# A change to a kernel

A Trainium2 kernel in raw Bass. Each change is traced through the code before it is run; then its result is given, and at the end why.

## The inputs

The reference program's inputs, by name, type and shape:

~~~text
x: float32 [8, 128, 512]
ctx_4096: float32 [8, 128, 512]
mask_BxSxS2_bk0: bool [8, 128, 128]
L0_attn_q_codes: int32 [512, 4096]
L0_attn_q_scales: float32 [4, 4096]
L0_attn_k_codes: int32 [512, 1024]
L0_attn_k_scales: float32 [4, 1024]
L0_attn_v_codes: int32 [512, 1024]
L0_attn_v_scales: float32 [4, 1024]
L0_attn_o_codes: int32 [4096, 512]
L0_attn_o_scales: float32 [32, 512]
L0_xattn_position_bias: float32 [32, 128, 128]
L0_xattn_ln_weight: float32 [512]
L0_xattn_w_q: float32 [4096, 512]
L0_xattn_w_k: float32 [4096, 512]
L0_xattn_w_v: float32 [4096, 512]
L0_xattn_w_out: float32 [512, 4096]
L0_ffn_gate_w: float32 [8, 512]
L0_ffn_lora_A: float32 [8, 64, 512]
L0_ffn_lora_B: float32 [8, 512, 64]
L1_attn_Wq: float32 [512, 512]
L1_attn_Wk: float32 [512, 128]
L1_attn_Wv: float32 [512, 128]
L1_attn_Wo: float32 [512, 512]
L1_xattn_Wq: float32 [512, 4096]
L1_xattn_bq: float32 [4096]
L1_xattn_Wkv: float32 [512, 2048]
L1_xattn_bkv: float32 [2048]
L1_xattn_Wo: float32 [4096, 512]
L1_xattn_bo: float32 [512]
L1_ffn_weight: float32 [512, 512]
L1_ffn_bias: float32 [512]
L1_ffn_lora_A: float32 [3, 16, 512]
L1_ffn_lora_B: float32 [3, 512, 16]
L1_ffn_lora_start_indices: int32 [4]
~~~

## The kernel

This version passes the check below. Parts that the changes do not touch are left out, as marked.

~~~python
import copy
from contextlib import ExitStack
import numpy as np
import concourse.bass as bass
from concourse import mybir
F32 = mybir.dt.float32
F32R = mybir.dt.float32r
I32 = mybir.dt.int32
U8 = mybir.dt.uint8
ALU = mybir.AluOpType
ACT = mybir.ActivationFunctionType
AX = mybir.AxisListType
# ... lines 13 to 18 left out
HALF = 4
TOK = HALF * S
# ... lines 21 to 26 left out
    return pe.matmul(out, stationary(LO), moving(HI), start=False, stop=last, skip_group_check=True)
def wait_count(eng, sem, count):
    if isinstance(count, int) and count <= 0:
        return
    eng.wait_ge(sem, count)
class Semaphores:
    def __init__(self, nc):
        self.nc, self.handles = nc, []
    def new(self, name):
        self.handles.append(self.nc.alloc_semaphore(name=name))
        return self.handles[-1]
    def clear(self):
        self.nc.clear_and_free_semaphores(self.handles)
        self.handles = []
        self.nc.all_engine_barrier()
def as_f32(ap):
    return ap.bitcast(F32)
class Moments:
    def __init__(self, ctx, nc, x):
        self.x = x
        self.stats = ctx.enter_context(nc.sbuf_tensor("moments_stats", [128, B, 6], F32))
        self.mean_var = ctx.enter_context(nc.sbuf_tensor("moments_mean_var", [128, B, 2], F32))
    def begin(self, sems, name):
        self.measured = sems.new(f"{name}_measured")
    def again(self, sems, name):
        other = copy.copy(self)
        other.begin(sems, name + "_again")
        return other
    def measure(self, dve, b, x_added, count):
        dve.wait_ge(x_added, count)
        dve.bn_stats(self.stats[:, b, :], self.x[:, b, :]).then_inc(self.measured, 1)
    def aggregate(self, dve, batches):
        for b in batches:
            dve.wait_ge(self.measured, b + 1)
            last = dve.bn_aggr(self.mean_var[:, b, :], self.stats[:, b, :])
        return last
class Norm:
    def __init__(self, ctx, sems, nc, name, moments, xT, scratch, banks, ident, rms_weight=None, rms_loaded=None):
        self.nc, self.moments, self.x, self.xT, self.scratch, self.banks, self.ident = nc, moments, moments.x, xT, scratch, banks, ident
        self.rms_weight, self.rms_loaded = rms_weight, rms_loaded
        self.factors = 1 if rms_weight is None else 2
        def small(n, shape):
            return ctx.enter_context(nc.sbuf_tensor(f"{name}_{n}", shape, F32))
        def sem(n):
            return sems.new(f"{name}_{n}")
        self.mean_var = moments.mean_var
        self.radicand = small("radicand", [128, self.factors, B])
        self.minus_half = small("minus_half", [128, self.factors, B])
        self.factor = small("factor", [128, self.factors, B])
        if rms_weight is not None:
            self.one_plus = small("one_plus", [128, B])
            self.mean_rstd = small("mean_rstd", [128, B])
            self.update_ready = sem("update_ready")
        self.moments_ready = sem("moments_ready")
        self.var_ready = sem("var_ready")
        self.radicand_ready = sem("radicand_ready") if rms_weight is not None else self.var_ready
        self.half_set = sem("half_set")
        self.factor_ready = sem("factor_ready")
        self.normed = sem("normed")
        self.transposed = sem("transposed")
        self.hi_ready = sem("xt_hi_ready")
        self.ready = sem("xt_ready")
    def statistics(self, dve, x_ready=None):
        for h in range(2):
            if x_ready is not None:
                for b in range(h * HALF, (h + 1) * HALF):
                    self.moments.measure(dve, b, x_ready[b], 16)
                self.moments.aggregate(dve, range(h * HALF, (h + 1) * HALF)).then_inc(self.moments_ready, 1)
                dve.wait_ge(self.moments_ready, h + 1)
            some = slice(h * HALF, (h + 1) * HALF)
            var, var_eps = self.mean_var[:, some, 1], self.radicand[:, 0, some]
            dve.tensor_scalar(var_eps, var, EPS, None, ALU.add).then_inc(self.var_ready, 1)
            if self.rms_weight is not None:
# ... lines 100 to 106 stand in the diff
            if b < B:
                if b % HALF == 0:
                    dve.wait_ge(self.factor_ready, b // HALF + 1)
                if b >= 2:
                    dve.wait_ge(self.transposed, b - 1)
                dve.tensor_scalar(self.scratch[:, b % 2, :], self.x[:, b, :], self.mean_var[:, b, 0:1],
                                  self.factor[:, self.factors - 1, b:b + 1], ALU.subtract, ALU.mult)\
# ... lines 114 to 119 stand in the diff
        dve.wait_ge(self.hi_ready, b + 1)
        if self.rms_weight is None:
            dve.tensor_tensor(self.xT[:, LO, :, tokens], bank, as_f32(self.xT[:, HI, :, tokens]), ALU.subtract)\
               .then_inc(self.ready, 1)
        else:
            for k in range(KT):
                last = dve.scalar_tensor_tensor(self.xT[:, LO, k, tokens], bank[:, k, :],
                                                self.rms_weight[:, k:k + 1],
                                                as_f32(self.xT[:, HI, k, tokens]), ALU.mult, ALU.subtract)
            last.then_inc(self.ready, 1)
    def update_x(self, dve):
        rstd = self.factor[:, 0, :]
        dve.tensor_scalar(self.one_plus[:], rstd, 1.0, None, ALU.add)
        dve.tensor_tensor(self.mean_rstd[:], self.mean_var[:, :, 0], rstd, ALU.mult).then_inc(self.update_ready, 1)
        dve.wait_ge(self.update_ready, 1)
        for b in range(B):
            last = dve.tensor_scalar(self.x[:, b, :], self.x[:, b, :], self.one_plus[:, b:b + 1],
                                     self.mean_rstd[:, b:b + 1], ALU.mult, ALU.subtract)
        last.then_inc(self.update_ready, 1)
        dve.wait_ge(self.update_ready, 2)
    def gpsimd(self, pool):
        pool.memset(self.minus_half[:], -0.5).then_inc(self.half_set, 1)
        pool.wait_ge(self.half_set, 1)
        for h in range(2):
            some = slice(h * HALF, (h + 1) * HALF)
            pool.wait_ge(self.radicand_ready, h + 1)
            pool.tensor_tensor(self.factor[:, :, some], self.radicand[:, :, some], self.minus_half[:, :, some],
                               ALU.pow).then_inc(self.factor_ready, 1)
    def tensor(self, pe, batches=range(B)):
        for b in batches:
            pe.wait_ge(self.normed, b + 1)
            if b >= 2:
                pe.wait_ge(self.ready, b - 1)
            for k in range(KT):
                last = pe.transpose(self.banks[:, b % 2, k * 128:(k + 1) * 128],
                                    self.scratch[:, b % 2, k * 128:(k + 1) * 128], self.ident[:])
            last.then_inc(self.transposed, 1)
    def scalar(self, act, batches=range(B)):
        if self.rms_weight is not None and batches[0] == 0:
            act.wait_ge(self.rms_loaded, 16)
        for b in batches:
            act.wait_ge(self.transposed, b + 1)
            bank = self.banks[:, b % 2, :].rearrange("p (k t) -> p k t", k=KT)
            tokens = slice(b * S, (b + 1) * S)
            if self.rms_weight is None:
                act.activation(self.xT[:, HI, :, tokens], bank, ACT.Copy).then_inc(self.hi_ready, 1)
            else:
                for k in range(KT):
                    last = act.activation(self.xT[:, HI, k, tokens], bank[:, k, :], ACT.Copy,
                                          scale=self.rms_weight[:, k:k + 1])
                last.then_inc(self.hi_ready, 1)
class Plan:
    PER_HALF = 6
    def __init__(self, shared_kv):
        self.shared_kv = shared_kv
        if shared_kv:
            self.heads, self.kv_heads, self.unit_batches = 4, 1, 1
            self.tasks = [("q", 0), ("k", 0), ("q", 1), ("q", 2), ("q", 3), ("v", 0)]
            self.phases = [[0, 1], [2, 3], [4], [5]]
            self.splits = {1: [("q", 0), ("k", 0)], 2: [("q", 1)], 3: [("q", 2)], 4: [("q", 3), ("v", 0)],
                           5: [("o", 0)], 6: [("o", 1), ("o", 2)], 7: [("o", 3)]}
        else:
            self.heads, self.kv_heads, self.unit_batches = 2, 2, 2
            self.tasks = [("q", 0), ("k", 0), ("q", 1), ("k", 1), ("v", 0), ("v", 1)]
            self.phases = [[0, 1, 2], [3, 4, 5]]
            self.splits = {0: [("q", 0), ("k", 0), ("q", 1)], 1: [("k", 1), ("v", 0), ("v", 1)],
                           2: [("o", 0)], 3: [("o", 1)]}
        self.groups = NH // self.heads
        self.half_units = HALF // self.unit_batches
        self.group_units = 2 * self.half_units
        self.units = self.groups * self.group_units
        self.order = [c for j in sorted(self.splits) for c in self.splits[j]]
# ... lines 192 to 210 left out
def each_step(eng, plan, step):
# ... lines 212 to 215 left out
    with eng.Fori(0, plan.groups // 2 - 1) as turn:
        for odd in (1, 0):
            for j in range(plan.group_units):
                step(turn * 2 + (2 - odd), j, False, odd)
# ... lines 220 to 222 left out
def attention(nc, sems, name, plan, moments, ident, weights, source, rope=None, causal=None, pad_mask=None,
              position_bias=None, rms_weight=None, codes=False, out_bias=None,
# ... lines 225 to 229 left out
    with ExitStack() as ctx:
        def sb(n, shape, dt=F32):
            return ctx.enter_context(nc.sbuf_tensor(f"{name}_{n}", shape, dt))
        def pb(n, shape):
            return ctx.enter_context(nc.psum_tensor(f"{name}_{n}", shape, F32))
# ... lines 235 to 244 left out
        def weight(kind, i, part, odd):
            if kind == "o":
                return w_o[:, part, 1 - odd, i, :]
            return {"q": w_q, "k": w_k, "v": w_v}[kind][:, part, i, :]
        staged = sb("staged", [128, P.slots, D + (biases is not None)], I32 if codes else F32)
        qT = sb("qT", [128, 2, 2, H, TOK], F32R)
        kT = sb("kT", [128, 2, 2, NK, TOK], F32R)
        v_tok = sb("v_tok", [128, 2, 2, HALF, NK * HD], F32R)
# ... lines 253 to 266 left out
        norm = Norm(ctx, sems, nc, f"{name}_norm", moments, xT, scratch, out_bank, ident, rms_cols, rms_loaded)
# ... lines 268 to 295 left out
        if codes:
# ... lines 297 to 322 left out
        if source is not None:
            if pad_mask is not None:
                context_ring = vT + [pad_add[:, h * HALF:(h + 1) * HALF, :].rearrange("p b k -> p (b k)")
# ... lines 326 to 343 left out
        def splits_at(g, j, fixed):
            for kind, i in P.splits.get(j, []):
                of = g + 1
                if fixed and not 0 <= of < P.groups:
                    continue
                yield kind, i, P.chunk_number((kind, i), g), P.chunk_slot((kind, i)), of
        def first_splits():
            for j in sorted(P.splits):
                if j < P.first_step:
                    for kind, i in P.splits[j]:
                        yield kind, i, P.chunk_number((kind, i), -1), P.chunk_slot((kind, i)), 0
# ... lines 355 to 376 left out
        def _(sp):
            def load(kind, i, number, slot, of):
# ... lines 379 to 384 left out
                if codes:
# ... lines 386 to 388 left out
            if x_dram is not None:
                for b in range(B):
                    if b == HALF:
# ... lines 392 to 397 left out
            for args in first_splits():
                load(*args)
# ... lines 400 to 418 left out
            def step(g, j, fixed, odd):
                for args in splits_at(g, j, fixed):
                    load(*args)
# ... lines 422 to 427 left out
                if fixed and g < 0 and j == P.first_step and out_bias is not None:
                    sp.wait_ge(norm.transposed, B)
# ... lines 430 to 434 left out
        def _(pe):
            if ident_dram is not None:
                pe.wait_ge(ident_loaded, 16)
            norm.tensor(pe, range(HALF))
            def step(g, j, fixed, odd):
# ... lines 440 to 460 left out
                if unit_there(s - 1, fixed):
# ... lines 462 to 464 left out
                    slot = odd if j > 0 else 1 - odd
                    pairs = P.pairs((j - 1) % UG)
                    for bi in range(BU):
                        number = (s - 1) * BU + bi
                        bank = (j - 1 + bi) % 2 if BU == 1 else bi
                        wait_count(pe, out_added, number - 1)
                        mine = [i for i, (b, h) in enumerate(pairs) if b == pairs[0][0] + bi]
                        for n, i in enumerate(mine):
                            h = pairs[i][1]
                            last = matmul3(pe, out_bank[:, bank, :], lambda p: outT[:, p, i * S:(i + 1) * S],
                                           lambda p: w_o[:, p, slot, h, :], n == 0, n == len(mine) - 1)
                        last.then_inc(out_done, 1)
                if unit_there(s, fixed):
                    wait_count(pe, probsT_ready, s + 1)
                    slot = P.half_of(j)
                    if j % UH == 0:
                        wait_count(pe, task_read, P.PER_HALF * (2 * g + slot + 1))
                    if P.shared_kv:
                        b = P.pairs(j)[0][0]
                        last = matmul3(pe, outT_bank[:], lambda p: v_tok[:, p, slot, b, :],
                                       lambda p: probsT[:, p, :], True, True)
                    else:
                        for i, (b, h) in enumerate(P.pairs(j)):
                            last = matmul3(pe, outT_bank[:, i * S:(i + 1) * S],
                                           lambda p: v_tok[:, p, slot, b, h * HD:(h + 1) * HD],
                                           lambda p: probsT[:, p, i * S:(i + 1) * S], True, True)
                    last.then_inc(attended, 1)
                for kind, i, k, half, number, slot in turns_at(g, j, fixed):
                    wait_count(pe, v_copied, P.kv_heads * half + i + 1)
                    for b in range(HALF):
                        last = pe.transpose(proj_bank[:, P.bank_of(k), b * S:(b + 1) * S],
                                            vT[i][:, b * S:(b + 1) * S], ident[:])
                    last.then_inc(projected, 1)
                for kind, i, k, half, number, slot in tasks_at(g, j, fixed):
                    bank = proj_bank[:, P.bank_of(k), :]
                    wait_count(pe, task_read, number - 2)
                    if slot == 0:
                        of = g + P.target(j)[0] // 2
                        wait_count(pe, chunk_ready, P.chunk_number((kind, i), of - 1) + 1)
                    if fixed and half < 2:
                        if k == 0:
                            pe.wait_ge(norm.ready, HALF * (half + 1))
                        if source is not None and k == 1:
                            pe.wait_ge(context_ready, KT * (half + 1))
                    src, w = {"q": (xT, w_q), "k": (kvT, w_k), "v": (kvT, w_v)}[kind]
                    for kt in range(KT):
                        last = matmul3(pe, bank, lambda p: w[:, p, i, kt * 128:(kt + 1) * 128],
                                       lambda p: src[:, p, kt, slot * TOK:(slot + 1) * TOK], kt == 0, kt == KT - 1)
                    last.then_inc(v_projected if kind == "v" else projected, 1)
                    if fixed and g < 0 and j == P.first_step and k < 2:
                        norm.tensor(pe, range(HALF + 2 * k, HALF + 2 * k + 2))
            each_step(pe, P, step)
        def v_part(part, slot, i):
            return v_tok[:, part, slot, :, i * HD:(i + 1) * HD]
        def v_bank(k):
            return proj_bank[:, P.bank_of(k), :].rearrange("p (b n) -> p b n", n=HD)
        @block.scalar
        def _(act):
            def split_high(args, cycle, odd):
                kind, i, number, slot, of = args
                if kind == "o":
                    wait_count(act, out_done, cycle * UG * BU)
                else:
                    wait_count(act, projected, last_task_use(kind, i, of))
                if codes:
                    wait_count(act, dequantized, number + 1)
                else:
                    act.wait_ge(chunk_loaded[slot], chunk_load_count(kind, i, cycle))
                raw = as_f32(staged[:, slot, 0:D]) if codes else staged[:, slot, 0:D]
                if biases is not None and kind != "o":
                    wait_count(act, task_read, last_task_use(kind, i, of))
                    act.activation(columns[kind][:, i:i + 1], staged[:, slot, D:D + 1], ACT.Copy)
                act.activation(weight(kind, i, HI, odd), raw, ACT.Copy).then_inc(chunk_hi, 1)
# ... lines 538 to 550 stand in the diff
            def tasks_high(g, j, fixed):
                for kind, i, k, half, number, slot in tasks_at(g, j, fixed):
                    bank = proj_bank[:, P.bank_of(k), :]
                    if kind in "qk":
                        out = (qT if kind == "q" else kT)[:, HI, slot, i, :]
                        if rope is not None:
                            act.wait_ge(rotated, P.qk_per_half * half + qk_place(k) + 1)
                            act.activation(out, direct[:, ring_of(k, slot), :], ACT.Copy)\
                               .then_inc(task_hi, 1)
                            continue
                        act.wait_ge(projected, number + 1)
                        done = task_hi
                    else:
                        out, done = vT[i], v_copied
                        act.wait_ge(v_projected, P.kv_heads * half + i + 1)
                        if pad_mask is not None and fixed and half == 0:
                            act.wait_ge(context_ready, 2 * KT)
                    if biases is not None:
                        act.activation(out, bank, ACT.Identity, bias=columns[kind][:, i:i + 1]).then_inc(done, 1)
                    else:
# ... lines 571 to 576 stand in the diff
                if rope is not None:
                    tasks_high(g - (j == 0), (j - 1) % UG, fixed)
                if unit_there(s + 1, fixed):
                    wait_count(act, bias_ready, s + 2)
                    scores = masked_scores if masked else score_bank[:]
                    for i in range(4):
                        last = act.activation(probs[:, i * S:(i + 1) * S], scores[:, i * S:(i + 1) * S], ACT.Exp,
                                              bias=exp_bias[:, i:i + 1], scale=scale, accum_out=exp_sum[:, i:i + 1])
                    last.then_inc(exped, 1)
                for kind, i, k, half, number, slot in turns_at(g, j, fixed):
                    act.wait_ge(projected, number + 1)
                    act.activation(v_part(HI, slot, i), v_bank(k), ACT.Copy).then_inc(task_hi, 1)
                if unit_there(s, fixed):
                    act.wait_ge(attended, s + 1)
                    wait_count(act, out_done, s * BU)
# ... lines 592 to 598 stand in the diff
        @block.vector
        def _(dve):
            def dequantize(chunks, cycle):
                for kind, i, number, slot, of in chunks:
                    dve.wait_ge(chunk_loaded[slot], chunk_load_count(kind, i, cycle))
# ... lines 604 to 612 stand in the diff
                dve.tensor_reduce(row_any[:], mask_bytes[:], AX.X, ALU.max).then_inc(mask_ready, 1)
                dve.wait_ge(mask_ready, 1)
# ... lines 615 to 620 stand in the diff
                       .then_inc(probsT_ready, 1)
                if unit_there(s + 1, fixed):
                    j1 = (j + 1) % UG
                    pairs = P.pairs(j1)
                    batch = P.half_of(j1) * HALF + pairs[0][0]
                    dve.wait_ge(scored, s + 2)
                    scores = score_bank[:].rearrange("p (i k) -> p i k", i=4)
                    out = masked_scores.rearrange("p (i k) -> p i k", i=4)
                    if causal is not None:
                        dve.tensor_tensor(out, scores, causal_add[:].unsqueeze(1).broadcast_to([128, 4, S]), ALU.add)\
                           .then_inc(biased, 1)
                        dve.wait_ge(biased, s + 2)
                        scores = out
                    if pad_mask is not None:
                        if j1 == 0:
                            dve.wait_ge(head_bias_loaded, 16 * (g + (j + 1) // UG + 1))
                        b4 = [128, BU, H, S]
                        dve.tensor_tensor(out.rearrange("p (b h) k -> p b h k", b=BU),
                                          scores.rearrange("p (b h) k -> p b h k", b=BU),
                                          head_bias[:].unsqueeze(1).broadcast_to(b4), ALU.add).then_inc(biased, 1)
                        wait_count(dve, biased, 2 * s + 3)
                        o4 = out.rearrange("p (b h) k -> p b h k", b=BU)
                        dve.tensor_tensor(o4, o4, pad_add[:, batch:batch + BU, :].unsqueeze(2).broadcast_to(b4),
                                          ALU.add).then_inc(biased, 1)
                        dve.wait_ge(biased, 2 * s + 4)
                        scores = out
                    dve.tensor_reduce(neg_max[:], scores, AX.X, ALU.max, negate=True).then_inc(row_max, 1)
                    if scale != 1.0:
                        dve.wait_ge(row_max, s + 2)
                        dve.tensor_scalar(exp_bias[:], neg_max[:], scale, None, ALU.mult).then_inc(bias_ready, 1)
                if unit_there(s - 1, fixed):
                    first = P.half_of((j - 1) % UG) * HALF + P.pairs((j - 1) % UG)[0][0]
                    for bi in range(BU):
                        bank = (j - 1 + bi) % 2 if BU == 1 else bi
                        dve.wait_ge(out_done, (s - 1) * BU + bi + 1)
                        xb = x[:, first + bi, :]
                        dve.tensor_tensor(xb, out_bank[:, bank, :], xb, ALU.add).then_inc(out_added, 1)
# ... lines 658 to 664 stand in the diff
                    dve.reciprocal(inv_sum[:], exp_sum[:]).then_inc(summed, 1)
                    if pad_mask is not None:
                        dve.wait_ge(summed, s + 2)
                        inv2 = inv_sum[:].rearrange("p (b h) -> p b h", b=BU)
                        dve.tensor_tensor(inv2, inv2, row_any[:, batch:batch + BU].unsqueeze(2)
                                          .broadcast_to([128, BU, H]), ALU.mult).then_inc(inv_ready, 1)
                    wait_count(dve, inv_ready, s + 2)
                    dve_probs = probs.rearrange("p (i k) -> p i k", i=4)
                    dve.tensor_tensor(dve_probs, dve_probs, inv_sum[:].unsqueeze(2).broadcast_to([128, 4, S]),
                                      ALU.mult).then_inc(probs_ready, 1)
                for kind, i, k, half, number, slot in turns_at(g, j, fixed):
                    dve.wait_ge(task_hi, number + 1)
                    dve.tensor_tensor(v_part(LO, slot, i), v_bank(k), as_f32(v_part(HI, slot, i)),
                                      ALU.subtract).then_inc(task_read, 1)
                if unit_there(s, fixed):
                    dve.wait_ge(outT_hi, s + 1)
                    dve.tensor_tensor(outT[:, LO, :], outT_bank[:], as_f32(outT[:, HI, :]), ALU.subtract)\
                       .then_inc(outT_ready, 1)
                for kind, i, k, half, number, slot in tasks_at(g, j, fixed):
                    bank = proj_bank[:, P.bank_of(k), :]
                    if kind in "qk" and rope is not None:
                        ring = ring_of(k, slot)
                        wait_count(dve, qk_ready, P.qk_per_half * half + qk_place(k) - 1)
                        dve.wait_ge(projected, number + 1)
                        def four(ap):
                            return ap.rearrange("p (b t) -> p b t", b=HALF)
                        for a, z, out in ((0, 128, direct), (64, 128, crossed), (0, 64, crossed)):
                            to = (a, z) if out is direct else ((a + 64) % 128, (a + 64) % 128 + 64)
                            table = cosine if out is direct else sine
                            last = dve.tensor_tensor(four(out[to[0]:to[1], ring, :]), four(bank[a:z]),
                                                     table[a:z, :].unsqueeze(1).broadcast_to([z - a, HALF, S]),
                                                     ALU.mult)
                        last.then_inc(task_read, 1)
                        continue
                    if kind == "v":
                        continue
                    dve.wait_ge(task_hi, number + 1)
                    out = qT if kind == "q" else kT
                    if biases is not None:
                        dve.scalar_tensor_tensor(out[:, LO, slot, i, :], bank, columns[kind][:, i:i + 1],
                                                 as_f32(out[:, HI, slot, i, :]), ALU.add, ALU.subtract)\
                           .then_inc(task_read, 1)
                    else:
                        dve.tensor_tensor(out[:, LO, slot, i, :], bank, as_f32(out[:, HI, slot, i, :]),
                                          ALU.subtract).then_inc(task_read, 1)
                if fixed and g < 0 and j == P.first_step and rms_weight is not None:
                    norm.update_x(dve)
                if fixed and g < 0 and j == P.first_step + 1 and pad_mask is not None:
                    set_up_mask()
                if fixed and g < 0 and j < P.first_step + 2 and out_bias is not None:
                    h = j - P.first_step
                    dve.wait_ge(out_bias_loaded, 16)
                    for b in range(h * HALF, (h + 1) * HALF):
                        last = dve.tensor_tensor(x[:, b, :], x[:, b, :], bias_o, ALU.add)
                    last.then_inc(out_biased, 1)
                    dve.wait_ge(out_biased, h + 1)
            each_step(dve, P, step)
            next_moments.aggregate(dve, range(B))
        @block.gpsimd
        def _(pool):
            def split_low(args, odd):
                kind, i, number, slot, of = args
                raw = as_f32(staged[:, slot, 0:D]) if codes else staged[:, slot, 0:D]
                wait_count(pool, chunk_hi, number + 1)
                pool.tensor_tensor(weight(kind, i, LO, odd), raw, as_f32(weight(kind, i, HI, odd)), ALU.subtract).then_inc(chunk_ready, 1)
            norm.gpsimd(pool)
            for args in first_splits():
                split_low(args, 1)
            def split_context(h):
                for n in range(h * KT, (h + 1) * KT):
                    raw, (k, tokens) = context_piece(n)
                    pool.wait_ge(context_hi, n + 1)
                    pool.tensor_tensor(kvT[:, LO, k, tokens], raw, as_f32(kvT[:, HI, k, tokens]),
                                       ALU.subtract).then_inc(context_ready, 1)
            if source is not None:
                split_context(0)
            def rotate_low(g, j, fixed):
                for kind, i, k, half, number, slot in tasks_at(g, j, fixed):
                    if kind in "qk":
                        out = qT if kind == "q" else kT
# ... lines 745 to 751 stand in the diff
                        if kind in "qk":
                            ring = ring_of(k, slot)
# ... lines 754 to 761 stand in the diff
class Splitter:
    def __init__(self, sems, nc, name):
        self.pieces = []
        self.high_done = sems.new(f"{name}_weight_hi")
        self.ready = sems.new(f"{name}_weight_ready")
    def add(self, loaded, count, raw, high, low):
        self.pieces.append((loaded, count, raw, high, low))
    def scalar(self, act, first=0, end=None):
        for loaded, count, raw, high, _ in self.pieces[first:end]:
            act.wait_ge(loaded, count)
            act.activation(high, raw, ACT.Copy).then_inc(self.high_done, 1)
    def gpsimd(self, pool, first=0, end=None):
        for n, (_, _, raw, high, low) in list(enumerate(self.pieces))[first:end]:
            pool.wait_ge(self.high_done, n + 1)
            pool.tensor_tensor(low, raw, as_f32(high), ALU.subtract).then_inc(self.ready, 1)
def expert_layer(nc, sems, moments, ident, gate_w, lora_a, lora_b):
    name, E, x = "moe", 8, moments.x
    with ExitStack() as ctx:
        def sb(n, shape, dt=F32):
            return ctx.enter_context(nc.sbuf_tensor(f"{name}_{n}", shape, dt))
        def pb(n, shape):
            return ctx.enter_context(nc.psum_tensor(f"{name}_{n}", shape, F32))
        def sem(n):
            return sems.new(f"{name}_{n}")
        xT = sb("xT", [128, 2, KT, B * S], F32R)
        scratch = sb("scratch", [128, 2, D])
        gate_raw, gate = sb("gate_raw", [128, KT, E]), sb("gate", [128, 2, KT, E], F32R)
        a_raw, a = sb("a_raw", [128, KT, D]), sb("a", [128, 2, KT, D], F32R)
        b_raw, b_w = sb("b_raw", [128, KT, D]), sb("b_w", [128, 2, KT, D], F32R)
        rank_first = sb("rank_first", [128, B, E])
        shifted, prob = sb("shifted", [128, B, E]), sb("prob", [128, B, E])
        equal, key, rest = sb("equal", [128, B, E]), sb("key", [128, B, E]), sb("rest", [128, B, E])
        chosen = [sb("chosen0", [128, B, E]), sb("chosen1", [128, B, E])]
        expert_weight = sb("expert_weight", [128, B, E])
        best = [sb("best0", [128, B]), sb("best1", [128, B])]
        top, total, inverse, best_key = (sb(n, [128, B]) for n in ("top", "total", "inverse", "best_key"))
        gateT = sb("gateT", [E, B * S])
        hidden_raw = sb("hidden_raw", [128, B, D])
        hidden = sb("hidden", [128, 2, D])
        hiddenT = sb("hiddenT", [128, 2, 2, D], F32R)
        norm_bank = pb("norm_bank", [128, 2, 512])
        gate_bank = pb("gate_bank", [128, 512])
        hidden_bank = pb("hidden_bank", [128, 2, 512])
        hiddenT_bank = pb("hiddenT_bank", [128, 512])
        y_bank = pb("y_bank", [128, 2, 512])
        norm = Norm(ctx, sems, nc, f"{name}_norm", moments, xT, scratch, norm_bank, ident)
        split = Splitter(sems, nc, name)
        loaded = [sem(f"loaded{i}") for i in range(3)]
        split.add(loaded[0], 16, gate_raw[:], gate[:, HI], gate[:, LO])
        for k in range(KT):
            split.add(loaded[1], 16, a_raw[:, k, :], a[:, HI, k, :], a[:, LO, k, :])
        for k in range(KT):
            split.add(loaded[2], 16, b_raw[:, k, :], b_w[:, HI, k, :], b_w[:, LO, k, :])
        rank_set, gated, exped, small, weighted_ready = (sem(n) for n in (
            "rank_set", "gated", "exped", "small", "weighted_ready"))
        gateT_done, gateT_copied, hidden_copied = sem("gateT_done"), sem("gateT_copied"), sem("hidden_copied")
        hidden_done, hidden_scaled, hidden_transposed = sem("hidden_done"), sem("hidden_scaled"), sem("hiddenT_done")
        hiddenT_hi, hiddenT_ready, y_done, y_added = (sem(n) for n in ("hiddenT_hi", "hiddenT_ready", "y_done", "y_added"))
        shifted_ready = sem("shifted_ready")
        moments.begin(sems, name)
        block = ctx.enter_context(nc.Block())
        @block.sync
        def _(sp):
            sp.dma_start(gate_raw[:], gate_w).then_inc(loaded[0], 16)
            sp.dma_start(a_raw[:], lora_a).then_inc(loaded[1], 16)
            sp.dma_start(b_raw[:], lora_b).then_inc(loaded[2], 16)
        @block.gpsimd
        def _(pool):
            pool.iota(rank_first[:], pattern=[[0, B], [-1, E]], base=E, channel_multiplier=0,
                      allow_small_or_imprecise_dtypes=True).then_inc(rank_set, 1)
            norm.gpsimd(pool)
            split.gpsimd(pool)
        @block.scalar
        def _(act):
            split.scalar(act, 0, 1)
            for h in range(2):
                norm.scalar(act, range(h * HALF, (h + 1) * HALF))
# ... lines 839 to 854 left out
        def _(pe):
            for h in range(2):
                norm.tensor(pe, range(h * HALF, (h + 1) * HALF))
                pe.wait_ge(split.ready, 1)
                pe.wait_ge(norm.ready, HALF * (h + 1))
# ... lines 860 to 896 left out
        def _(dve):
            norm.statistics(dve)
            norm.vector(dve)
# ... lines 900 to 953 left out
def adapter_layer(nc, sems, moments, ident, weight, bias, lora_a, lora_b, starts, out):
    name, N, R, x = "ffn", 3, 16, moments.x
    with ExitStack() as ctx:
        def sb(n, shape, dt=F32):
            return ctx.enter_context(nc.sbuf_tensor(f"{name}_{n}", shape, dt))
        def pb(n, shape):
            return ctx.enter_context(nc.psum_tensor(f"{name}_{n}", shape, F32))
# ... lines 961 to 982 left out
        norm = Norm(ctx, sems, nc, f"{name}_norm", moments, xT, scratch, norm_bank, ident)
# ... lines 984 to 1005 left out
        def _(pool):
# ... lines 1007 to 1010 left out
            norm.gpsimd(pool)
            split.gpsimd(pool)
        @block.scalar
        def _(act):
            split.scalar(act, 0, 1)
            norm.scalar(act, range(HALF))
            split.scalar(act, 1)
            norm.scalar(act, range(HALF, B))
# ... lines 1019 to 1024 left out
        def _(pe):
            norm.tensor(pe, range(HALF))
            pe.wait_ge(split.ready, 1)
            pe.wait_ge(norm.ready, HALF)
# ... lines 1029 to 1035 left out
            norm.tensor(pe, range(HALF, HALF + 2))
            down(1)
            norm.tensor(pe, range(HALF + 2, B))
            pe.wait_ge(small_loaded, 48)
            pe.wait_ge(split.ready, 1 + KT)
            pe.wait_ge(norm.ready, B)
# ... lines 1042 to 1058 left out
        def _(dve):
            norm.statistics(dve)
            norm.vector(dve)
# ... lines 1062 to 1090 left out
def small_attention(nc, sems, moments, ident, w_q_dram, w_k_dram, w_v_dram, w_o_dram, rope_q, rope_k, causal, parities, swap_dram):
# ... lines 1092 to 1096 left out
    with ExitStack() as ctx:
        def sb(n, shape, dt=F32):
            return ctx.enter_context(nc.sbuf_tensor(f"{name}_{n}", shape, dt))
        def pb(n, shape):
            return ctx.enter_context(nc.psum_tensor(f"{name}_{n}", shape, F32))
# ... lines 1102 to 1128 left out
        norm = Norm(ctx, sems, nc, f"{name}_norm", moments, xT, scratch, proj_bank, ident)
# ... lines 1130 to 1176 left out
        def _(pe):
            for h in range(2):
                norm.tensor(pe, range(h * HALF, (h + 1) * HALF))
                pe.wait_ge(split.ready, N_KV)
                pe.wait_ge(norm.ready, HALF * (h + 1))
# ... lines 1182 to 1186 left out
            for n in range(len(tasks) + 1):
# ... lines 1188 to 1202 left out
                if n == 1:
                    pe.wait_ge(vT_copied, 2)
                    for b in range(B):
                        last = pe.transpose(out_bank[:, b // HALF, (b % HALF) * 128:(b % HALF + 1) * 128],
                                            vT[:, b // HALF, (b % HALF) * S:(b % HALF + 1) * S], ident[:])
# ... lines 1208 to 1254 left out
        def _(act):
            split.scalar(act, 0, N_KV)
            norm.scalar(act)
# ... lines 1258 to 1267 left out
            for n, (kind, t, h) in enumerate(tasks):
# ... lines 1269 to 1278 left out
                if n == 1:
# ... lines 1280 to 1283 left out
                    for i in range(2):
                        for par in range(2):
                            last = act.activation(heads(v_tok[:, i * HALF:(i + 1) * HALF, par, :])[:, :, :, par, :],
                                                  heads(out_bank[:, i, :].rearrange("p (b n) -> p b n", b=HALF))
# ... lines 1288 to 1314 left out
        def _(dve):
            norm.statistics(dve)
            norm.vector(dve)
            dve.wait_ge(const_loaded, 16 * 7)
            def four(ap):
                return ap.rearrange("p (b t) -> p b t", b=HALF)
            def table(ap):
                return ap[:].unsqueeze(1).broadcast_to([128, HALF, S])
# ... lines 1323 to 1377 left out
        def _(pool):
            norm.gpsimd(pool)
# ... lines 1380 to 1392 left out
def decoder(nc, a, out):
    with ExitStack() as ctx:
        x = ctx.enter_context(nc.sbuf_tensor("x_stream", [128, B, D], F32))
        ident = ctx.enter_context(nc.sbuf_tensor("ident", [128, 128], F32))
        moments = Moments(ctx, nc, x)
        sems = Semaphores(nc)
        attention(nc, sems, "a0", Plan(shared_kv=True), moments, ident,
                  {"q": a["q0"], "k": a["k0"], "v": a["v0"], "o": a["o0"], "q_scales": a["q0_scales"],
                   "k_scales": a["k0_scales"], "v_scales": a["v0_scales"], "o_scales": a["o0_scales"]},
                  None, rope=(a["cos0"], a["sin0"]), causal=a["causal"], codes=True, scale=HD ** -0.5,
# ... lines 1403 to 1499 left out
~~~

## The check

Each version is built for the chip and then run in the instruction-level simulator with its race detector on. The run must end, and the outputs must be finite and agree with the reference within bounds. A version can fail by a data race, a semaphore race, a deadlock, NaN or inf, wrong values, a read of memory that it has not written, or a refusal by the build. The simulator fills memory that was never written with NaN and refuses most reads of bytes that still belong to an earlier tile.

## Change 1, to the kernel above

~~~diff
--- before.py
+++ after.py
@@ -100,7 +100,7 @@
                 dve.wait_ge(self.var_ready, h + 1)
                 dve.scalar_tensor_tensor(self.radicand[:, 1, some], var_eps, EPS, var, ALU.mult, ALU.add)\
                    .then_inc(self.radicand_ready, 1)
-    def vector(self, dve):
+    def vector(self, dve, after_batch=lambda b: None):
         if self.rms_weight is not None:
             dve.wait_ge(self.rms_loaded, 16)
         for b in range(B + 1):
@@ -114,6 +114,7 @@
                    .then_inc(self.normed, 1)
             if b >= 1:
                 self.vector_low(dve, b - 1)
+            after_batch(b)
     def vector_low(self, dve, b):
         bank = self.banks[:, b % 2, :].rearrange("p (k t) -> p k t", k=KT)
         tokens = slice(b * S, (b + 1) * S)
@@ -538,13 +539,17 @@
             def split_all(chunks, cycle, odd):
                 for args in chunks:
                     split_high(args, cycle, odd)
-            split_all(list(first_splits()), -1, 1)
+            if not codes:
+                split_all(list(first_splits()), -1, 1)
             def split_context(h):
                 for n in range(h * KT, (h + 1) * KT):
                     raw, (k, tokens) = context_piece(n)
                     act.wait_ge(context_loaded[n], 16)
                     act.activation(kvT[:, HI, k, tokens], raw, ACT.Copy).then_inc(context_hi, 1)
-            norm.scalar(act, range(HALF))
+            for b in range(HALF):
+                norm.scalar(act, [b])
+                if codes and b >= 1:
+                    split_all(list(first_splits())[b - 1:b], -1, 1)
             if source is not None:
                 split_context(0)
             norm.scalar(act, range(HALF, B))
@@ -571,6 +576,9 @@
                         act.activation(out, bank, ACT.Copy).then_inc(done, 1)
             def step(g, j, fixed, odd):
                 s = g * UG + j
+                before = fixed and g < 0
+                if before:
+                    split_all(list(splits_at(g, j, fixed)), g, odd)
                 if unit_there(s, fixed):
                     act.wait_ge(probs_transposed, s + 1)
                     act.activation(probsT[:, HI, :], probsT_bank[:], ACT.Copy).then_inc(probsT_hi, 1)
@@ -592,7 +600,8 @@
                     act.activation(outT[:, HI, :], outT_bank[:], ACT.Copy).then_inc(outT_hi, 1)
                 if rope is None:
                     tasks_high(g, j, fixed)
-                split_all(list(splits_at(g, j, fixed)), g, odd)
+                if not before:
+                    split_all(list(splits_at(g, j, fixed)), g, odd)
                 if late_context(g, j, fixed):
                     split_context(1)
             each_step(act, P, step)
@@ -604,9 +613,7 @@
                     dve.scalar_tensor_tensor(as_f32(staged[:, slot, :]), staged[:, slot, :], 8.0, scales[:, slot, :],
                                               ALU.subtract, ALU.mult).then_inc(dequantized, 1)
             norm.statistics(dve, x_loaded)
-            if codes:
-                dequantize(list(first_splits()), -1)
-            norm.vector(dve)
+            norm.vector(dve, lambda b: dequantize(list(first_splits())[b - 1:b] if codes and b >= 1 else [], -1))
             def set_up_mask():
                 dve.wait_ge(context_ready, 2 * KT)
                 dve.tensor_scalar(pad_add[:], mask_bytes[:], 1.0, -MASKED, ALU.subtract, ALU.mult)
@@ -615,6 +622,9 @@
             wait_count(dve, const_loaded, 16 * n_consts)
             def step(g, j, fixed, odd):
                 s = g * UG + j
+                before = fixed and g < 0
+                if codes and before:
+                    dequantize(list(splits_at(g, j, fixed)), g)
                 if unit_there(s, fixed):
                     dve.wait_ge(probsT_hi, s + 1)
                     dve.tensor_tensor(probsT[:, LO, :], probsT_bank[:], as_f32(probsT[:, HI, :]), ALU.subtract)\
@@ -658,7 +668,7 @@
                     if fixed and s - 1 >= (P.groups - 1) * UG:
                         for bi in range(BU):
                             next_moments.measure(dve, first + bi, out_added, (s - 1) * BU + bi + 1)
-                if codes:
+                if codes and not before:
                     dequantize(list(splits_at(g, j, fixed)), g)
                 if unit_there(s + 1, fixed):
                     dve.wait_ge(exped, s + 2)
@@ -745,7 +755,13 @@
                         pool.wait_ge(task_hi, number + 1)
                         pool.tensor_tensor(out[:, LO, slot, i, :], direct[:, ring_of(k, slot), :],
                                            as_f32(out[:, HI, slot, i, :]), ALU.subtract).then_inc(qk_ready, 1)
+            def split_chunks(g, j, fixed, odd):
+                for args in splits_at(g, j, fixed):
+                    split_low(args, odd)
             def step(g, j, fixed, odd):
+                before = fixed and g < 0
+                if before:
+                    split_chunks(g, j, fixed, odd)
                 if rope is not None:
                     rotate_low(g - (j == 0), (j - 1) % UG, fixed)
                     for kind, i, k, half, number, slot in tasks_at(g, j, fixed):
@@ -754,8 +770,8 @@
                             pool.wait_ge(task_read, number + 1)
                             pool.tensor_tensor(direct[:, ring, :], direct[:, ring, :], crossed[:, ring, :], ALU.add)\
                                 .then_inc(rotated, 1)
-                for args in splits_at(g, j, fixed):
-                    split_low(args, odd)
+                if not before:
+                    split_chunks(g, j, fixed, odd)
                 if late_context(g, j, fixed):
                     split_context(1)
             each_step(pool, P, step)
~~~

### Trace

**Step 1. The hunks in order.**
- `Norm.vector` gains `after_batch`, a callback run at the end of each trip b = 0..8.
- ACT preamble: with `codes`, the initial `split_all` is spread over `norm.scalar(act, [b])`, b = 0..3. It touches `staged`, the HI weights, `dequantized` and `chunk_hi`.
- ACT `step`: for `fixed and g < 0`, the splits move to the step's start.
- DVE preamble: `dequantize` of the first chunks moves from before `norm.vector` into the callback.
- DVE `step`: the dequantization moves to the start when g < 0.
- Pool `step`: `split_low` moves ahead of the rope work when g < 0.
- No allocation, shape or semaphore is added.

**Step 2. How many chunks are in `first_splits`?**
DVE takes slices `[b - 1:b]` for b = 1..8. ACT takes them only for b = 1, 2, 3, so it covers indices 0, 1, 2. A fourth chunk would be dequantized but not split in the preamble, while Pool still runs `for args in first_splits(): split_low(args, 1)`. The count depends on `P.first_step`, whose definition is left out, but the printed order constrains it.

In the shared plan UG = 8. At j = 0 PE waits `task_read` for `PER_HALF * (2 * g + slot + 1)` before attending, so the v turn must fall in step 7 or earlier. In each PE step, turns stand before tasks, and a turn waits `v_copied`, which follows the v task. The v task is therefore in step 6 at the latest. It is the fourth of `[[0, 1], [2, 3], [4], [5]]`. With one phase per step, phase 0 is in step 3. Then j < 3 gives q0, k0, q1: three chunks.

In the other plan UG = 4. The v task falls in step 2 and phase 0 in step 1, and j < 1 gives q0, k0, q1: again three. The weight order agrees: q2 is split at 3 and used at 4. This is an inference from the printed order, and it makes the ACT slices complete.

**Step 3. Does the interleaved preamble close a wait cycle?**
DVE trip 0 issues `normed` 1. Trip 1 issues `normed` 2, then `vector_low(0)` waits `hi_ready` 1. ACT batch 0 supplies that from `transposed` 1. DVE then dequantizes chunk 0.

ACT batch 1 needs `transposed` 2, available from `normed` 2. Its split of chunk 0 needs `dequantized` 1, from DVE trip 1.

DVE trip 2 waits `transposed` 1, issues `normed` 3, waits `hi_ready` 2 (already past on ACT) and dequantizes chunk 1. ACT batch 2 needs `transposed` 3. PE needs `normed` 3 and `ready` 1, both given. ACT then splits chunk 1 with `dequantized` 2.

DVE trip 3 issues `normed` 4, waits `hi_ready` 3 and dequantizes chunk 2. ACT issues `hi_ready` 3 before its split of chunk 1, so nothing loops. ACT batch 3 gives `hi_ready` 4, then waits `dequantized` 3, given by trip 3. This part closes.

**Step 4. The second half of the norm.**
DVE is still inside `norm.vector`, while PE transposes batches 4 and 5 only after the first task's matmuls. Those wait `chunk_ready` 1 and `norm.ready` 4. DVE trip 4 waits `transposed` 3, issues `normed` 5 and runs `vector_low(3)` on `hi_ready` 4, giving `ready` 4. Chunk 0 has passed DVE trip 1 and the ACT batch 1 split.

Pool reaches it after `norm.gpsimd`, whose radicands are both made in `norm.statistics`, before any batch. PE can run q0 and transpose batches 4 and 5. Trip 5 waits `transposed` 4, already reached, and issues `normed` 6. Then k0 needs `chunk_ready` 2 from chunk 1, and batches 6 and 7 follow. DVE trips 6 to 8 meet `transposed` 5 to 7 and `hi_ready` 6 to 8. The callback supplies every chunk by trip 3, before the first dependence on a task. Deadlock is not found here.

**Step 5. Are slices and arguments legal?**
`batches[0] == 0` works on `[0]`, so the rms wait is still made once before batch 0. For b = 0 the DVE conditional selects `[]`, so a slice starting at -1 is never used. Slices past the list are empty. Other `norm.vector(dve)` calls use the default callback. Without `codes` the ACT preamble keeps its order.

**Step 6. The g = -1 steps: can an earlier dequantization or split wait for later work?**
Step 3 handles q2 (number 3), step 4 q3 and v0 (4, 5), step 5 o0, step 6 o1 and o2, step 7 o3. SP issues `load` first in its step. DVE then dequantizes, ACT splits high, Pool splits low, all first in theirs. The slot wait inside `load` is left out. If it asks for an earlier chunk's `chunk_ready`, Pool has produced it in number order, from the preamble or an earlier step.

Step 4 as a case: Pool's `rotate_low` for q0 and k0 now stands behind the splits of q3 and v0, and ACT's `tasks_high` for them likewise. DVE's q1 waits `qk_ready` 1, but DVE dequantizes q3 and v0 before that wait. ACT can split, then make `task_hi`; Pool can split, then make `qk_ready`. Pool's step 3 needs `task_read` only from DVE's step 3. The order on all three engines agrees.

In step 7 DVE's dequantization passes only the scoring of unit 0. Chunk o3 does not use `scored` in any printed line. SP's left-out waits are not guessed at.

**Step 7. Could an earlier high split overwrite a weight in use?**
A projection chunk waits `projected` for `last_task_use(kind, i, of)` with of = 0. No group precedes group 0, so there is no earlier reader. An `o` chunk has cycle -1, and `wait_count` skips a nonpositive count. The first output matmuls come with unit 0, at g ≥ 0. The HI and LO regions for k1, v0, v1 or q2, q3, v0 differ in `i` or kind from those the current tasks read. No overlap follows.

**Step 8. Bias columns and same-engine reads.**
A moved split may write `columns[kind][:, i:i + 1]` before `tasks_high` reads other indices. A reader of the new column waits for its projection, which waits `chunk_ready`, from Pool, after `chunk_hi`. The `chunk_hi` activation follows the column write on ACT, whose queue the Trainium skill's PSUM page gives as strict FIFO. The path closes by semaphore rather than by adjacency.

**Step 9. In-place data and counts.**
`dequantize` writes `staged`; ACT waits `dequantized` at number + 1, and Pool waits `chunk_hi` at number + 1. DVE makes numbers 0, 1, 2 in trips 1 to 3, then 3 onward in the steps. ACT uses the same sequence. Each semaphore retains one producing engine and one increment per chunk, so no new ambiguous wait appears. PSUM accesses by the norm and tasks keep their own waits.

**Step 10. Return to the steady loop.**
`before = fixed and g < 0` short-circuits for symbolic g. For g ≥ 0 the old placement executes on ACT, DVE and Pool. Python conditions prevent duplicates: exactly one of the two calls runs (on DVE, with `codes`). Late context splitting stays after the chunk splits.

**Step 11. Weighing.**
No race or cycle was found. The riskiest new access is ACT's read of a `staged` chunk amid the norm, closed by `wait_count(act, dequantized, number + 1)`. The remaining risk is the left-out `first_step`, inferred to give exactly three chunks in both plans, and the hidden SP waits. The forecast is a pass.

Verdict before the run: it passes the check (chance of passing: 87 in 100).

### Result

The version passed the check.

## Why change 1 passed

A near version deadlocked:

~~~text
DeadlockException: Deadlock detected!
simulate(): machine quiescent with 37 timeline(s) still parked — deadlock:
  core 0 I-2378: parked on SemWait { wait: SyncWait { sync_type: semaphore, id: 145, ant_name: Some("a0_dequantized"), wait_mode: sem_ge_imm, wait_value: Some(1), wait_reg: None }, receive_overhead_ns: 8 }
  core 0 I-3193: parked on SemWait { wait: SyncWait { sync_type: semaphore, id: 106, ant_name: Some("a0_norm_xt_hi_ready"), wait_mode: sem_ge_imm, wait_value: Some(1), wait_reg: None }, receive_overhead_ns: 7 }
[cut]
~~~

From that version to this one:

~~~diff
--- before.py
+++ after.py
@@ -540,5 +540,6 @@
                 for args in chunks:
                     split_high(args, cycle, odd)
-            split_all(list(first_splits()), -1, 1)
+            if not codes:
+                split_all(list(first_splits()), -1, 1)
             def split_context(h):
                 for n in range(h * KT, (h + 1) * KT):
@@ -546,5 +547,8 @@
                     act.wait_ge(context_loaded[n], 16)
                     act.activation(kvT[:, HI, k, tokens], raw, ACT.Copy).then_inc(context_hi, 1)
-            norm.scalar(act, range(HALF))
+            for b in range(HALF):
+                norm.scalar(act, [b])
+                if codes and b >= 1:
+                    split_all(list(first_splits())[b - 1:b], -1, 1)
             if source is not None:
                 split_context(0)
~~~

The change could most easily have closed a cycle between ACT and DVE in the first attention's preamble. DVE now dequantizes the first chunks only from the callback, after `vector_low(dve, b - 1)`, and that call waits `dve.wait_ge(self.hi_ready, b + 1)`. `hi_ready` comes from ACT's `norm.scalar`. So ACT must run `norm.scalar` for a batch before it waits for a chunk's `dequantized`. The loop `norm.scalar(act, [b])` followed by `if codes and b >= 1: split_all(list(first_splits())[b - 1:b], -1, 1)` keeps that order: ACT gives `hi_ready` b + 1 before it waits for chunk b - 1, which DVE dequantizes in trip b, after waiting for `hi_ready` no higher than b.

The near version kept `split_all(list(first_splits()), -1, 1)` ahead of all of `norm.scalar`. The message shows both ends: I-2378 parked on `a0_dequantized` at 1 and I-3193 on `a0_norm_xt_hi_ready` at 1. ACT waited for chunk 0, and DVE waited in trip 1 for batch 0's high copy, which stood behind that wait in ACT's stream. The engine names are inferred from the code; the message gives only ids and semaphores. The rule is from the code: each engine meets its own waits in program order, so the two waits form a cycle.

On a chip. No chip run of this version is shown, and a pass in the simulator leaves that open.

The trace in hindsight. The forecast was right. Step 3 decided it: it paired DVE trips 1 to 3 with ACT batches 0 to 3 and found each `hi_ready` issued before the matching `dequantized` wait, which is the cycle of the near version. Recounted, the values hold: `hi_ready` 1, 2, 3 admit chunks 0, 1, 2.

Step 2 took three first chunks from the order of the task and turn code, since `first_step` is left out; only the shared plan is called with `codes=True` in the printed lines. Step 6 left SP's slot waits open. The pass settles that these close no cycle in the simulator. One detail of step 4 is false: it has DVE trips 6 to 8 meet `transposed` 5 to 7, but that wait stands under `if b < B:`, so trips 6 and 7 wait for `transposed` 5 and 6, and trip 8 waits only for `hi_ready` 8. This does not affect the verdict.

To carry over. When work that one engine waits for is moved behind another wait in its producer's stream, and the waiting engine issues what satisfies that second wait, check that it does so before it waits for the moved work.
